# A change to a kernel

A Trainium2 kernel in Tile for eight cores. Each change is traced through the code before it is run; then its result is given, and at the end why.

## The inputs

From the reference program:

~~~python
kernel_name = 'mk_flamingo_gated_d1_seqx_r8_45d129'
~~~

The reference program's inputs, by name, type and shape, before any split over the cores:

~~~text
x: bfloat16 [2, 256, 256]
ctx_512: bfloat16 [2, 512, 64]
g_xattn: bfloat16 [1]
g_ffn: bfloat16 [1]
L0_xattn_Wq: bfloat16 [2048, 256]
L0_xattn_w_kc_q: bfloat16 [16, 128, 192]
L0_xattn_w_kc_kv: bfloat16 [16, 128, 64]
L0_xattn_W_qr: bfloat16 [16, 192, 64]
L0_xattn_W_kr: bfloat16 [16, 64, 64]
L0_xattn_Wo: bfloat16 [256, 2048]
L0_ffn_gate_w: bfloat16 [64, 256]
L0_ffn_gu_w: bfloat16 [64, 128, 256]
L0_ffn_dp_w: bfloat16 [64, 256, 64]
L0_ffn_sh_gate_w: bfloat16 [64, 256]
L0_ffn_sh_up_w: bfloat16 [64, 256]
L0_ffn_sh_down_w: bfloat16 [256, 64]
L0_ffn_sh_gate1_w: bfloat16 [1, 256]
~~~

## The kernel

This version passes the check below.

~~~python
import numpy as np
from concourse import mybir
from concourse.masks import make_identity
AF = mybir.ActivationFunctionType
ALU = mybir.AluOpType
AX = mybir.AxisListType
BF = mybir.dt.bfloat16
F32 = mybir.dt.float32
ALL = ("core_a", "core_b", "hbm")
def input_shard_spec():
    return {
        "x": ("core_a", ("core_b", "hbm"), None),
        "ctx_512": ("core_a", None, None),
        "L0_xattn_Wq": (ALL, None),
        "L0_xattn_w_kc_q": (ALL, None, None),
        "L0_xattn_w_kc_kv": (ALL, None, None),
        "L0_xattn_W_qr": (ALL, None, None),
        "L0_xattn_W_kr": (ALL, None, None),
        "L0_xattn_Wo": (None, ALL),
        "L0_ffn_gu_w": (ALL, None, None),
        "L0_ffn_dp_w": (ALL, None, None),
    }
def rope_table():
    d = np.arange(0, 64, 2, dtype=np.float32)
    inv = 1.0 / 10000.0 ** (d / 64)
    t = np.arange(512, dtype=np.float32)
    fr = t[:, None] * inv[None, :].astype(np.float32)
    sin = np.repeat(np.sin(fr), 2, axis=-1)
    cos = np.repeat(np.cos(fr), 2, axis=-1)
    sin[:, :32] *= -1.0
    tab = np.stack([cos.reshape(128, 4, 64), sin.reshape(128, 4, 64)], axis=1)
    return np.ascontiguousarray(tab.astype(np.float32)).reshape(128, 512)
ENG = mybir.EngineType
def kernel(tc, ins, outs):
    nc = tc.nc
    tab_d = nc.inline_tensor(rope_table(), name="rope_tab")
    with tc.sbuf_pool(name="sb", bufs=1) as sb, tc.psum_pool(name="ps", bufs=1) as ps:
        with tc.manual_schedule(engines={ENG.PE, ENG.DVE, ENG.Activation, ENG.Pool, ENG.SP}):
            body(tc, nc, ins, outs[0], tab_d, sb, ps)
def body(tc, nc, ins, out, tab_d, sb, ps):
    V, A, G, T = nc.vector, nc.scalar, nc.gpsimd, nc.tensor
    mm = T.matmul
    def S(shape, dt, name):
        return sb.tile(shape, dt, name=name)
    cnt = [0]
    def P(tag, shape=(128, 512), dt=F32):
        cnt[0] += 1
        return ps.tile(list(shape), dt, tag=tag, bufs=2, name=f"p{tag}{cnt[0]}")
    x_own = S([64, 256], BF, "x_own")
    ctx = S([128, 4, 64], BF, "ctx")
    tab = S([128, 2, 4, 64], F32, "tab")
    wq = S([128, 2, 256], BF, "wq")
    wkq = S([128, 2, 192], BF, "wkq")
    wkv = S([128, 2, 64], BF, "wkv")
    wqr = S([96, 2, 2, 64], BF, "wqr")
    wkr = S([64, 2, 64], BF, "wkr")
    wo = S([128, 2, 256], BF, "wo")
    s1 = S([128, 256], BF, "s1")
    s2 = S([65, 256], BF, "s2")
    shd = S([128, 2, 64], BF, "shd")
    gw = S([128, 4, 256], BF, "gw")
    uw = S([128, 4, 256], BF, "uw")
    dpw = S([128, 2, 8, 64], BF, "dpw")
    gx = S([128, 2], BF, "gx")
    D1, D2 = nc.sync.dma_start, nc.scalar.dma_start
    D1(out=x_own[:], in_=ins["x"][0])
    D2(out=wkq[:], in_=ins["L0_xattn_w_kc_q"][:].rearrange("h k q -> k h q"))
    D1(out=wq[:], in_=ins["L0_xattn_Wq"][:].rearrange("(h k) d -> k h d", h=2))
    D2(out=wqr[:], in_=ins["L0_xattn_W_qr"][:].rearrange("h (c p) r -> p h c r", c=2))
    A.preload_act_table_set("natural_log_exp_and_others")
    D1(out=ctx[:], in_=ins["ctx_512"][0].rearrange("(p j) d -> p j d", j=4))
    D1(out=wkr[:], in_=ins["L0_xattn_W_kr"][:].rearrange("h d r -> d h r"))
    D1(out=tab[:].rearrange("p a j d -> p (a j d)"), in_=tab_d[:])
    D1(out=wo[:], in_=ins["L0_xattn_Wo"][:].rearrange("(c n) k -> n c k", c=2))
    D1(out=gx[:, 0:1], in_=ins["g_xattn"][:].unsqueeze(0).to_broadcast([128, 1]))
    D1(out=gx[:, 1:2], in_=ins["g_ffn"][:].unsqueeze(0).to_broadcast([128, 1]))
    D1(out=wkv[:], in_=ins["L0_xattn_w_kc_kv"][:].rearrange("h k d -> k h d"))
    gs = ins["L0_ffn_gu_w"][:].rearrange("(q e) i d -> e i q d", e=2)
    for e2 in range(2):
        D1(out=gw[64 * e2:64 * e2 + 64], in_=gs[e2, 0:64])
    for e2 in range(2):
        D1(out=uw[64 * e2:64 * e2 + 64], in_=gs[e2, 64:128])
    for c in range(2):
        D1(out=dpw[:, c], in_=ins["L0_ffn_dp_w"][:, 128 * c:128 * c + 128, :].rearrange("e p i -> p e i"))
    D1(out=s1[0:64, :], in_=ins["L0_ffn_gate_w"][:])
    D1(out=s1[64:128, :], in_=ins["L0_ffn_sh_gate_w"][:])
    D1(out=s2[0:64, :], in_=ins["L0_ffn_sh_up_w"][:])
    D1(out=s2[64:65, :], in_=ins["L0_ffn_sh_gate1_w"][:])
    D1(out=shd[:], in_=ins["L0_ffn_sh_down_w"][:].rearrange("(c p) i -> p c i", c=2))
    ident = S([128, 128], BF, "ident")
    ident2 = S([128, 64], BF, "ident2")
    sel = S([128, 4, 128], BF, "sel")
    selt = S([128, 4, 64], BF, "selt")
    eps = S([128, 1], F32, "eps")
    wtr = S([128, 8, 64], BF, "wtr")
    q0 = S([128, 8, 64], BF, "q0")
    q1 = S([128, 8, 64], BF, "q1")
    ka0 = S([128, 4, 128], BF, "ka0")
    ka1 = S([128, 4, 128], BF, "ka1")
    kv = S([128, 4, 132], BF, "kv")
    dum = S([128, 512], BF, "dum")
    xnT_all = S([128, 8, 2, 64], BF, "xnT_all")
    o_all = S([128, 8, 256], BF, "o_all")
    xn1T_all = S([128, 8, 2, 64], BF, "xn1T_all")
    rec = S([128, 4, 256], BF, "rec")
    fin_all = S([64, 8, 256], BF, "fin_all")
    V.memset(dum[:], 0.0)
    V.memset(eps[:], 1e-5)
    make_identity(nc, ident[:])
    V.memset(q0[64:128], 0.0)
    V.memset(q1[0:64], 0.0)
    pd = P("D")
    for i in range(10):
        mm(pd[:], dum[:, 0:128], dum[:], start=True, stop=True)
    def ln_stats(src, nm):
        st = S([64, 6], F32, nm + "st")
        ag = S([64, 2], F32, nm + "ag")
        lv = S([64, 2], F32, nm + "lv")
        V.bn_stats(st[:], src)
        V.bn_aggr(ag[:], st[:])
        A.activation(lv[:, 0:1], ag[:, 1:2], AF.Ln, bias=eps[0:64])
        A.activation(lv[:, 1:2], lv[:, 0:1], AF.Exp, scale=-0.5)
        xc = S([64, 256], BF, nm + "xc")
        V.tensor_scalar(xc[:], src, ag[:, 0:1], None, op0=ALU.subtract)
        dg = S([64, 64], BF, nm + "dg")
        V.tensor_scalar(dg[:], ident[0:64, 0:64], lv[:, 1:2], None, op0=ALU.mult)
        return xc, dg
    def ln_T(xc, dg, nm):
        pt = P("C", (128, 2, 64))
        for c in range(2):
            mm(pt[:, c], xc[:, 128 * c:128 * c + 128], dg[:], start=True, stop=True)
        xT = S([128, 2, 64], BF, nm + "xT")
        return pt, xT
    with tc.collective(
        replica_groups=[list(range(8))],
        shared_outs=[xnT_all[:], o_all[:], xn1T_all[:], rec[:], fin_all[:], q0[0:64], q1[64:128], wtr[0:8]],
        sems=9,
    ) as cc:
        sems = cc.sems
        bc = cc.remote_dma_broadcast_einops
        G.memset(wtr[:], 0.0)
        G.memset(ka0[64:128], 1.0)
        G.memset(ka1[0:64], 1.0)
        G.memset(kv[:, :, 128:129], 1.0)
        xc, dg = ln_stats(x_own[:], "l1")
        t1 = S([96, 2, 2, 256], BF, "t1")
        pus = []
        for u, tag in enumerate("AABB"):
            h, c = u // 2, u % 2
            pu = P(tag, (96, 256))
            mm(pu[:], wkq[:, h, 96 * c:96 * c + 96], wq[:, h, :], start=True, stop=True)
            pus.append(pu)
        V.tensor_copy(t1[:, 0, 0], pus[0][:])
        A.copy(t1[:, 0, 1], pus[1][:])
        pt, xT = ln_T(xc, dg, "l1")
        V.tensor_copy(xT[:], pt[:])
        bc(xnT_all[:], xT[:], remote_sem=sems[0], repeat="R p c t -> S p R c t")
        V.tensor_copy(t1[:, 1, 0], pus[2][:])
        A.copy(t1[:, 1, 1], pus[3][:])
        pk = P("C", (64, 2, 64), BF)
        for h in range(2):
            T.transpose(pk[:, h], wkr[:, h, :], ident[0:64, 0:64])
        p2 = [P("A", (64, 256)), P("B", (64, 256))]
        t2 = S([64, 2, 256], BF, "t2")
        for h in range(2):
            for c in range(2):
                mm(p2[h][:], wqr[:, h, c, :], t1[:, h, c, :], start=(c == 0), stop=(c == 1))
        wkrT = S([64, 2, 64], BF, "wkrT")
        A.copy(wkrT[:], pk[:])
        V.tensor_copy(t2[:, 0], p2[0][:])
        A.copy(t2[:, 1], p2[1][:])
        p3 = P("D", (128, 2, 2, 64))
        mh = S([128, 2, 128], BF, "mh")
        for h in range(2):
            for c in range(2):
                mm(p3[:, c, h], t2[:, h, 128 * c:128 * c + 128], wkrT[:, h, :], start=True, stop=True)
        A.copy(mh[:].rearrange("p c (h k) -> p c h k", h=2), p3[:])
        r1 = S([128, 4, 64], F32, "r1")
        r2 = S([128, 4, 64], F32, "r2")
        V.tensor_tensor(r1[:], ctx[:], tab[:, 0], op=ALU.mult)
        V.tensor_tensor(r2[:, :, 0:32], ctx[:, :, 32:64], tab[:, 1, :, 0:32], op=ALU.mult)
        V.tensor_tensor(r2[:, :, 32:64], ctx[:, :, 0:32], tab[:, 1, :, 32:64], op=ALU.mult)
        V.tensor_tensor(kv[:, :, 0:64], r1[:], r2[:], op=ALU.add)
        V.tensor_copy(kv[:, :, 64:128], kv[:, :, 0:64])
        cc.wait_inc(sems[0], 16, acquire=[xnT_all[:]])
        pqs = [P("A", (128, 4, 64)), P("B", (128, 4, 64))]
        for k in range(2):
            for c in range(2):
                mm(pqs[k][:], mh[:, c, :], xnT_all[:, 4 * k:4 * k + 4, c, :], start=(c == 0), stop=(c == 1))
        qs = S([128, 8, 64], BF, "qs")
        V.tensor_copy(qs[:, 0:4], pqs[0][:])
        A.copy(qs[:, 4:8], pqs[1][:])
        bc(q0[0:64], qs[0:64], remote_sem=sems[1], rearrange="R p S t -> S p R t")
        bc(q1[64:128], qs[64:128], remote_sem=sems[2], rearrange="R p S t -> S p R t")
        pkv = [P("C", (128, 4, 128), BF), P("D", (128, 4, 128), BF)]
        for j in range(4):
            T.transpose(pkv[0][:, j], kv[:, j, 0:128], ident[:])
        for j in range(4):
            T.transpose(pkv[1][:, j], kv[:, j, 0:128], ident[:])
        V.tensor_copy(ka0[0:64], pkv[0][0:64])
        A.copy(ka1[64:128], pkv[1][64:128])
        ga = S([128, 8], F32, "ga")
        A.activation(ga[:, 0:2], gx[:], AF.Abs)
        A.activation(ga[:, 2:4], ga[:, 0:2], AF.Exp, scale=-2.0)
        A.activation(ga[:, 4:6], gx[:], AF.Sign)
        tg = S([128, 4], F32, "tg")
        V.tensor_scalar(tg[:, 0:2], ga[:, 2:4], -1.0, 1.0, op0=ALU.mult, op1=ALU.add)
        V.tensor_scalar(tg[:, 2:4], ga[:, 2:4], 1.0, None, op0=ALU.add)
        V.reciprocal(tg[:, 2:4], tg[:, 2:4])
        V.tensor_tensor(tg[:, 0:2], tg[:, 0:2], tg[:, 2:4], op=ALU.mult)
        V.tensor_tensor(tg[:, 0:2], tg[:, 0:2], ga[:, 4:6], op=ALU.mult)
        po = P("A", (128, 2, 2, 128), BF)
        for h in range(2):
            for c in range(2):
                T.transpose(po[:, h, c], wo[:, c, 128 * h:128 * h + 128], ident[:])
        woT = S([128, 2, 256], BF, "woT")
        V.tensor_copy(woT[:], po[:].rearrange("p h c n -> p h (c n)"))
        po2 = P("B", (128, 256))
        for h in range(2):
            mm(po2[64 * h:64 * h + 64, :], wkv[:, h, :], woT[:, h, :], start=True, stop=True)
        osb = S([128, 256], BF, "osb")
        A.activation(osb[:], po2[:], AF.Copy, scale=tg[:, 0:1])
        bc(o_all[:], osb[:], remote_sem=sems[3], repeat="R p f -> S p R f")
        V.tensor_tensor(ident2[:], ident[:, 0:64], ident[:, 64:128], op=ALU.add)
        gT = S([128, 4, 2, 128], BF, "gT")
        uT = S([128, 4, 2, 128], BF, "uT")
        dT = S([128, 4, 2, 128], BF, "dT")
        ws = S([128, 2, 193], BF, "ws")
        shdT = S([64, 2, 128], BF, "shdT")
        def prep_gu(src, dst, pp, tag, eng):
            pw = P(tag, (128, 2, 2, 128), BF)
            for p in range(2):
                for c in range(2):
                    T.transpose(pw[:, p, c], src[:, 2 * pp + p, 128 * c:128 * c + 128], ident[:])
            eng(dst[:, 2 * pp:2 * pp + 2], pw[:])
        def prep_d(c, tag, eng):
            pw = P(tag, (128, 4, 128), BF)
            for p in range(4):
                T.transpose(pw[:, p], dpw[:, c, 2 * p:2 * p + 2, :].rearrange("p e i -> p (e i)"), ident[:])
            eng(dT[:, :, c, :], pw[:])
        def prep_s(c, tag, eng):
            pw = P(tag, (128, 2, 128), BF)
            T.transpose(pw[:, 0], s1[:, 128 * c:128 * c + 128], ident[:])
            T.transpose(pw[:, 1, 0:65], s2[:, 128 * c:128 * c + 128], ident[0:65, 0:65])
            eng(ws[:, c], pw[:].rearrange("p a b -> p (a b)")[:, 0:193])
        def prep_sh(tag, eng):
            pw = P(tag, (64, 2, 128), BF)
            for c in range(2):
                T.transpose(pw[:, c], shd[:, c, :], ident[:])
            eng(shdT[:], pw[:])
        prep_gu(gw, gT, 0, "C", V.tensor_copy)
        prep_gu(gw, gT, 1, "D", A.copy)
        prep_gu(uw, uT, 0, "C", V.tensor_copy)
        cc.wait_inc(sems[1], 16, acquire=[q0[0:64]])
        cc.wait_inc(sems[2], 16, acquire=[q1[64:128]])
        nm = S([128, 8], F32, "nm")
        ctxn = S([128, 4, 2, 64], BF, "ctxn")
        ctxT = S([128, 4, 128], BF, "ctxT")
        ex = S([128, 4, 2, 4, 128], BF, "ex")
        px = P("D", (64, 256))
        mm(px[:], ident[0:64, 0:64], x_own[:], start=True, stop=False)
        def scores(r):
            pa = P("A")
            mm(pa[64:128], q0[:, r, :], ka0[:].rearrange("p j l -> p (j l)"), start=True, stop=True)
            mm(pa[0:64], q1[:, r, :], ka1[:].rearrange("p j l -> p (j l)"), start=True, stop=True)
            V.tensor_reduce(nm[:, r:r + 1], pa[:], axis=AX.X, op=ALU.max, negate=True)
        def diag(g):
            rs = slice(2 * g, 2 * g + 2)
            V.tensor_tensor(q0[64:128, rs], ident2[64:128].unsqueeze(1).to_broadcast([64, 2, 64]),
                            nm[64:128, rs].unsqueeze(2).to_broadcast([64, 2, 64]), op=ALU.mult)
            G.tensor_tensor(q1[0:64, rs], ident2[0:64].unsqueeze(1).to_broadcast([64, 2, 64]),
                            nm[0:64, rs].unsqueeze(2).to_broadcast([64, 2, 64]), op=ALU.mult)
        def expo(g):
            for h, (q, ka) in enumerate(((q0, ka0), (q1, ka1))):
                pb = P("B", (128, 4, 128))
                for j in range(4):
                    mm(pb[:, j], ka[:, j, :], q[:, 2 * g:2 * g + 2, :].rearrange("p r t -> p (r t)"), start=True, stop=True)
                A.activation(ex[:, g, h], pb[:], AF.Exp)
        pcs = {}
        def pv(g):
            pc = P("C", (128, 2, 65))
            pcs[g] = pc
            for h in range(2):
                for j in range(4):
                    mm(pc[:, h], ex[:, g, h, j, :], kv[:, j, 64:129], start=(j == 0), stop=(j == 3))
        def norm(g):
            pc = pcs[g]
            ri = S([128, 2], F32, f"ri{g}")
            V.reciprocal(ri[:], pc[:, :, 64])
            V.tensor_tensor(ctxn[:, g], pc[:, :, 0:64], ri[:].unsqueeze(2).to_broadcast([128, 2, 64]), op=ALU.mult)
        def oproj(g):
            pct = P("C", (128, 128), BF)
            T.transpose(pct[:], ctxn[:, g].rearrange("p h d -> p (h d)"), ident[:])
            A.copy(ctxT[:, g], pct[:])
        def oproj2(g):
            for r in (2 * g, 2 * g + 1):
                mm(px[:], ctxT[:, g, 64 * (r % 2):64 * (r % 2) + 64], o_all[:, r, :], start=False, stop=(r == 7))
        scores(0)
        scores(1)
        prep_gu(uw, uT, 1, "C", A.copy)
        diag(0)
        scores(2)
        prep_d(0, "C", A.copy)
        expo(0)
        scores(3)
        diag(1)
        scores(4)
        prep_d(1, "C", A.copy)
        expo(1)
        pv(0)
        scores(5)
        diag(2)
        norm(0)
        scores(6)
        cc.wait_inc(sems[3], 16, acquire=[o_all[:]])
        oproj(0)
        expo(2)
        pv(1)
        scores(7)
        diag(3)
        norm(1)
        oproj2(0)
        oproj(1)
        expo(3)
        oproj2(1)
        pv(2)
        norm(2)
        oproj(2)
        prep_s(0, "A", A.copy)
        oproj2(2)
        pv(3)
        prep_s(1, "A", V.tensor_copy)
        prep_sh("A", A.copy)
        norm(3)
        oproj(3)
        oproj2(3)
        G.memset(sel[:], 0.0)
        for p in range(4):
            G.tensor_copy(
                sel[0:8, p, :].rearrange("p (e i) -> p e i", e=2),
                ident[0:8, 2 * p:2 * p + 2].unsqueeze(2).to_broadcast([8, 2, 64]),
            )
        i16 = S([128, 16], BF, "i16")
        xc2, dg2 = ln_stats(px[:], "l2")
        pt2, xn1T = ln_T(xc2, dg2, "l2")
        V.tensor_copy(xn1T[:], pt2[:])
        bc(xn1T_all[:], xn1T[:], remote_sem=sems[4], repeat="R p c t -> S p R c t")
        pr = P("C", (64, 193))
        for c in range(2):
            mm(pr[:], xn1T[:, c, :], ws[:, c, :], start=(c == 0), stop=(c == 1))
        nmx = S([64, 1], F32, "nmx")
        V.tensor_reduce(nmx[:], pr[:, 0:64], axis=AX.X, op=ALU.max, negate=True)
        le = S([64, 64], F32, "le")
        A.activation(le[:], pr[:, 0:64], AF.Exp, bias=nmx[:])
        A.preload_act_table_set("silu_and_others")
        t8 = S([64, 8], F32, "t8")
        V.max(t8[:], pr[:, 0:64])
        wu = S([64, 64], F32, "wu")
        wsum = S([64, 2], F32, "wsum")
        V.scalar_tensor_tensor(wu[:], pr[:, 0:64], t8[:, 7:8], le[:], op0=ALU.is_ge, op1=ALU.mult, accum_out=wsum[:, 0:1])
        V.reciprocal(wsum[:, 1:2], wsum[:, 0:1])
        wn = S([64, 64], BF, "wn")
        V.tensor_scalar(wn[:], wu[:], wsum[:, 1:2], tg[0:64, 1:2], op0=ALU.mult, op1=ALU.mult)
        pwt = P("D", (64, 64), BF)
        T.transpose(pwt[:], wn[:], ident[0:64, 0:64])
        wts = S([64, 64], BF, "wts")
        V.tensor_copy(wts[:], pwt[:])
        bc(wtr[0:8], wts[:], remote_sem=sems[5], rearrange="R (S e) t -> S e R t", sizes={"S": 8})
        x1 = S([64, 256], F32, "x1")
        V.tensor_copy(x1[:], px[:])
        V.tensor_copy(i16[:], ident[:, 0:16])
        for k in range(1, 8):
            V.tensor_tensor(i16[:], i16[:], ident[:, 16 * k:16 * k + 16], op=ALU.add)
        G.memset(selt[:], 0.0)
        for t in range(4):
            G.tensor_copy(selt[:, t, 16 * t:16 * t + 16], i16[:])
        cc.wait_inc(sems[4], 16, acquire=[xn1T_all[:]])
        def xcols(c, t):
            return xn1T_all[:, :, c, 16 * t:16 * t + 16]
        pds = {}
        its, iws, sgs, pus, wbs, pgs = {}, {}, {}, {}, {}, {}
        def gate(p):
            pg = P("A", (128, 4, 8, 16))
            xv = xn1T_all[:].rearrange("p r c (t i) -> p c t r i", t=4)
            for c in range(2):
                mm(pg[:], gT[:, p, c, :], xv[:, c], start=(c == 0), stop=(c == 1))
            sg = S([128, 512], BF, f"sg{p}")
            A.activation(sg[:], pg[:].rearrange("p t r i -> p (t r i)"), AF.Silu)
            sgs[p] = sg
        def up(p):
            pu = P("B", (128, 4, 8, 16))
            xv = xn1T_all[:].rearrange("p r c (t i) -> p c t r i", t=4)
            for c in range(2):
                mm(pu[:], uT[:, p, c, :], xv[:, c], start=(c == 0), stop=(c == 1))
            it = S([128, 512], BF, f"it{p}")
            V.tensor_tensor(it[:], pu[:].rearrange("p t r i -> p (t r i)"), sgs[p][:], op=ALU.mult)
            its[p] = it
        def wgt(p):
            pwb = P("C", (128, 4, 8, 16))
            mm(pwb[:], sel[:, p, :], wtr[:].rearrange("p r (t i) -> p t r i", t=4), start=True, stop=True)
            wb = S([128, 512], BF, f"wb{p}")
            A.copy(wb[:], pwb[:].rearrange("p t r i -> p (t r i)"))
            iw = S([128, 512], BF, f"iw{p}")
            V.tensor_tensor(iw[:], its[p][:], wb[:], op=ALU.mult)
            iws[p] = iw
        def down(p):
            for k in range(2):
                if p == 0:
                    pds[k] = P("D", (128, 2, 256))
                for t2_ in range(2):
                    t = 2 * k + t2_
                    mm(pds[k][:, t2_], iws[p][:, 128 * t:128 * t + 128], dT[:, p].rearrange("p c n -> p (c n)"),
                       start=(p == 0 and t2_ == 0), stop=(p == 3 and t2_ == 1))
        gate(0)
        up(0)
        gate(1)
        up(1)
        cc.wait_inc(sems[5], 16, acquire=[wtr[0:8]])
        wgt(0)
        gate(2)
        up(2)
        wgt(1)
        gate(3)
        up(3)
        down(0)
        wgt(2)
        down(1)
        wgt(3)
        down(2)
        down(3)
        part = S([128, 4, 256], BF, "part")
        V.tensor_copy(part[:, 0:2], pds[0][:])
        A.copy(part[:, 2:4], pds[1][:])
        bc(rec[:, 0:2], part[:, 0:2], remote_sem=sems[6], rearrange="R (S i) t f -> S (R i) t f", sizes={"S": 8})
        bc(rec[:, 2:4], part[:, 2:4], remote_sem=sems[7], rearrange="R (S i) t f -> S (R i) t f", sizes={"S": 8})
        shs = S([64, 64], BF, "shs")
        A.activation(shs[:], pr[:, 64:128], AF.Silu)
        sm = S([64, 3], F32, "sm")
        A.activation(sm[:, 0:1], pr[:, 192:193], AF.Tanh, scale=0.5)
        shi = S([64, 64], BF, "shi")
        V.tensor_tensor(shi[:], pr[:, 128:192], shs[:], op=ALU.mult)
        psi = P("A", (64, 64), BF)
        T.transpose(psi[:], shi[:], ident[0:64, 0:64])
        shiT = S([64, 64], BF, "shiT")
        V.tensor_copy(shiT[:], psi[:])
        psh = P("B", (64, 256))
        mm(psh[:], shiT[:], shdT[:].rearrange("p c n -> p (c n)"), start=True, stop=True)
        V.tensor_scalar(sm[:, 1:2], sm[:, 0:1], 0.5, 0.5, op0=ALU.mult, op1=ALU.add)
        V.tensor_scalar(sm[:, 2:3], sm[:, 1:2], tg[0:64, 1:2], None, op0=ALU.mult)
        base = S([64, 256], F32, "base")
        V.scalar_tensor_tensor(base[:], psh[:], sm[:, 2:3], x1[:], op0=ALU.mult, op1=ALU.add)
        fin = S([64, 256], BF, "fin")
        pf = P("A", (64, 256))
        for k in range(2):
            cc.wait_inc(sems[6 + k], 16, acquire=[rec[:, 2 * k:2 * k + 2]])
            for t in (2 * k, 2 * k + 1):
                mm(pf[:], selt[:, t, :], rec[:, t, :], start=(t == 0), stop=(t == 3))
        V.tensor_tensor(fin[:], pf[:], base[:], op=ALU.add)
        bc(fin_all[:], fin[:], remote_sem=sems[8], repeat="R p f -> S p R f")
        cc.wait_inc(sems[8], 16, acquire=[fin_all[:]])
    nc.sync.dma_start(out=out[:, :, :].rearrange("b (r t) d -> t (b r) d", t=64), in_=fin_all[:])
~~~

## The check

Each version is built for the chip and then run in the instruction-level simulator with its race detector on. The run must end, and the outputs must be finite and agree with the reference within bounds. A version can fail by a data race, a semaphore race, a deadlock, NaN or inf, wrong values, a read of memory that it has not written, or a refusal by the build. The simulator fills memory that was never written with NaN and refuses most reads of bytes that still belong to an earlier tile. Tile gives a tile its slot at its first write; tiles of one tag take their slots in the order in which the code first writes them, while other ready work may be reordered; a deadlock over slots is found when the kernel is built.

## Change 1, to the kernel above

~~~diff
--- before.py
+++ after.py
@@ -25,11 +25,10 @@
     inv = 1.0 / 10000.0 ** (d / 64)
     t = np.arange(512, dtype=np.float32)
     fr = t[:, None] * inv[None, :].astype(np.float32)
-    sin = np.repeat(np.sin(fr), 2, axis=-1)
-    cos = np.repeat(np.cos(fr), 2, axis=-1)
-    sin[:, :32] *= -1.0
-    tab = np.stack([cos.reshape(128, 4, 64), sin.reshape(128, 4, 64)], axis=1)
-    return np.ascontiguousarray(tab.astype(np.float32)).reshape(128, 512)
+    sin, cos = np.sin(fr), np.cos(fr)
+    sin[:, :16] *= -1.0
+    tab = np.stack([cos.reshape(128, 4, 32), sin.reshape(128, 4, 32)], axis=1)
+    return np.ascontiguousarray(tab.astype(np.float32)).reshape(128, 256)
 ENG = mybir.EngineType
 def kernel(tc, ins, outs):
     nc = tc.nc
@@ -43,12 +42,12 @@
     def S(shape, dt, name):
         return sb.tile(shape, dt, name=name)
     cnt = [0]
-    def P(tag, shape=(128, 512), dt=F32):
+    def P(bank, shape=(128, 512), dt=F32):
         cnt[0] += 1
-        return ps.tile(list(shape), dt, tag=tag, bufs=2, name=f"p{tag}{cnt[0]}")
-    x_own = S([64, 256], BF, "x_own")
+        return ps.tile(list(shape), dt, tag=f"b{bank}", bufs=1, name=f"p{bank}_{cnt[0]}")
+    x_own = S([64, 260], BF, "x_own")
     ctx = S([128, 4, 64], BF, "ctx")
-    tab = S([128, 2, 4, 64], F32, "tab")
+    tab = S([128, 2, 4, 32], F32, "tab")
     wq = S([128, 2, 256], BF, "wq")
     wkq = S([128, 2, 192], BF, "wkq")
     wkv = S([128, 2, 64], BF, "wkv")
@@ -63,18 +62,18 @@
     dpw = S([128, 2, 8, 64], BF, "dpw")
     gx = S([128, 2], BF, "gx")
     D1, D2 = nc.sync.dma_start, nc.scalar.dma_start
-    D1(out=x_own[:], in_=ins["x"][0])
+    A.preload_act_table_set("natural_log_exp_and_others")
+    D1(out=x_own[:, 0:256], in_=ins["x"][0])
+    D2(out=wqr[:], in_=ins["L0_xattn_W_qr"][:].rearrange("h (c p) r -> p h c r", c=2))
+    D1(out=wkr[:], in_=ins["L0_xattn_W_kr"][:].rearrange("h d r -> d h r"))
     D2(out=wkq[:], in_=ins["L0_xattn_w_kc_q"][:].rearrange("h k q -> k h q"))
     D1(out=wq[:], in_=ins["L0_xattn_Wq"][:].rearrange("(h k) d -> k h d", h=2))
-    D2(out=wqr[:], in_=ins["L0_xattn_W_qr"][:].rearrange("h (c p) r -> p h c r", c=2))
-    A.preload_act_table_set("natural_log_exp_and_others")
-    D1(out=ctx[:], in_=ins["ctx_512"][0].rearrange("(p j) d -> p j d", j=4))
-    D1(out=wkr[:], in_=ins["L0_xattn_W_kr"][:].rearrange("h d r -> d h r"))
+    D2(out=ctx[:], in_=ins["ctx_512"][0].rearrange("(p j) d -> p j d", j=4))
     D1(out=tab[:].rearrange("p a j d -> p (a j d)"), in_=tab_d[:])
     D1(out=wo[:], in_=ins["L0_xattn_Wo"][:].rearrange("(c n) k -> n c k", c=2))
+    D1(out=wkv[:], in_=ins["L0_xattn_w_kc_kv"][:].rearrange("h k d -> k h d"))
     D1(out=gx[:, 0:1], in_=ins["g_xattn"][:].unsqueeze(0).to_broadcast([128, 1]))
     D1(out=gx[:, 1:2], in_=ins["g_ffn"][:].unsqueeze(0).to_broadcast([128, 1]))
-    D1(out=wkv[:], in_=ins["L0_xattn_w_kc_kv"][:].rearrange("h k d -> k h d"))
     gs = ins["L0_ffn_gu_w"][:].rearrange("(q e) i d -> e i q d", e=2)
     for e2 in range(2):
         D1(out=gw[64 * e2:64 * e2 + 64], in_=gs[e2, 0:64])
@@ -89,8 +88,10 @@
     D1(out=shd[:], in_=ins["L0_ffn_sh_down_w"][:].rearrange("(c p) i -> p c i", c=2))
     ident = S([128, 128], BF, "ident")
     ident2 = S([128, 64], BF, "ident2")
+    ones = S([128, 128], BF, "ones")
     sel = S([128, 4, 128], BF, "sel")
     selt = S([128, 4, 64], BF, "selt")
+    i16 = S([128, 16], BF, "i16")
     eps = S([128, 1], F32, "eps")
     wtr = S([128, 8, 64], BF, "wtr")
     q0 = S([128, 8, 64], BF, "q0")
@@ -100,37 +101,18 @@
     kv = S([128, 4, 132], BF, "kv")
     dum = S([128, 512], BF, "dum")
     xnT_all = S([128, 8, 2, 64], BF, "xnT_all")
-    o_all = S([128, 8, 256], BF, "o_all")
+    o_all = S([128, 8, 260], BF, "o_all")
     xn1T_all = S([128, 8, 2, 64], BF, "xn1T_all")
     rec = S([128, 4, 256], BF, "rec")
     fin_all = S([64, 8, 256], BF, "fin_all")
     V.memset(dum[:], 0.0)
     V.memset(eps[:], 1e-5)
+    V.memset(x_own[:, 256:260], 0.0)
     make_identity(nc, ident[:])
-    V.memset(q0[64:128], 0.0)
-    V.memset(q1[0:64], 0.0)
-    pd = P("D")
-    for i in range(10):
-        mm(pd[:], dum[:, 0:128], dum[:], start=True, stop=True)
-    def ln_stats(src, nm):
-        st = S([64, 6], F32, nm + "st")
-        ag = S([64, 2], F32, nm + "ag")
-        lv = S([64, 2], F32, nm + "lv")
-        V.bn_stats(st[:], src)
-        V.bn_aggr(ag[:], st[:])
-        A.activation(lv[:, 0:1], ag[:, 1:2], AF.Ln, bias=eps[0:64])
-        A.activation(lv[:, 1:2], lv[:, 0:1], AF.Exp, scale=-0.5)
-        xc = S([64, 256], BF, nm + "xc")
-        V.tensor_scalar(xc[:], src, ag[:, 0:1], None, op0=ALU.subtract)
-        dg = S([64, 64], BF, nm + "dg")
-        V.tensor_scalar(dg[:], ident[0:64, 0:64], lv[:, 1:2], None, op0=ALU.mult)
-        return xc, dg
-    def ln_T(xc, dg, nm):
-        pt = P("C", (128, 2, 64))
-        for c in range(2):
-            mm(pt[:, c], xc[:, 128 * c:128 * c + 128], dg[:], start=True, stop=True)
-        xT = S([128, 2, 64], BF, nm + "xT")
-        return pt, xT
+    def dummy(n, cols=512, bank=7):
+        pd = P(bank)
+        for _ in range(n):
+            mm(pd[:, 0:cols], dum[:, 0:128], dum[:, 0:cols], start=True, stop=True)
     with tc.collective(
         replica_groups=[list(range(8))],
         shared_outs=[xnT_all[:], o_all[:], xn1T_all[:], rec[:], fin_all[:], q0[0:64], q1[64:128], wtr[0:8]],
@@ -138,52 +120,75 @@
     ) as cc:
         sems = cc.sems
         bc = cc.remote_dma_broadcast_einops
-        G.memset(wtr[:], 0.0)
         G.memset(ka0[64:128], 1.0)
         G.memset(ka1[0:64], 1.0)
         G.memset(kv[:, :, 128:129], 1.0)
-        xc, dg = ln_stats(x_own[:], "l1")
-        t1 = S([96, 2, 2, 256], BF, "t1")
-        pus = []
-        for u, tag in enumerate("AABB"):
-            h, c = u // 2, u % 2
-            pu = P(tag, (96, 256))
-            mm(pu[:], wkq[:, h, 96 * c:96 * c + 96], wq[:, h, :], start=True, stop=True)
-            pus.append(pu)
-        V.tensor_copy(t1[:, 0, 0], pus[0][:])
-        A.copy(t1[:, 0, 1], pus[1][:])
-        pt, xT = ln_T(xc, dg, "l1")
+        G.memset(ones[:], 1.0 / 256)
+        dummy(6)
+        st = S([64, 6], F32, "st")
+        ag = S([64, 2], F32, "ag")
+        lv = S([64, 2], F32, "lv")
+        V.bn_stats(st[:], x_own[:, 0:256])
+        V.bn_aggr(ag[:], st[:])
+        A.activation(lv[:, 0:1], ag[:, 1:2], AF.Ln, bias=eps[0:64])
+        A.activation(lv[:, 1:2], lv[:, 0:1], AF.Exp, scale=-0.5)
+        xc = S([64, 256], BF, "xc")
+        V.tensor_scalar(xc[:], x_own[:, 0:256], ag[:, 0:1], None, op0=ALU.subtract)
+        dg = S([64, 64], BF, "dg")
+        V.tensor_scalar(dg[:], ident[0:64, 0:64], lv[:, 1:2], None, op0=ALU.mult)
+        pt = P(6, (128, 2, 64))
+        for c in range(2):
+            mm(pt[:, c], xc[:, 128 * c:128 * c + 128], dg[:], start=True, stop=True)
+        xT = S([128, 2, 64], BF, "xT")
         V.tensor_copy(xT[:], pt[:])
         bc(xnT_all[:], xT[:], remote_sem=sems[0], repeat="R p c t -> S p R c t")
-        V.tensor_copy(t1[:, 1, 0], pus[2][:])
-        A.copy(t1[:, 1, 1], pus[3][:])
-        pk = P("C", (64, 2, 64), BF)
-        for h in range(2):
-            T.transpose(pk[:, h], wkr[:, h, :], ident[0:64, 0:64])
-        p2 = [P("A", (64, 256)), P("B", (64, 256))]
-        t2 = S([64, 2, 256], BF, "t2")
-        for h in range(2):
-            for c in range(2):
-                mm(p2[h][:], wqr[:, h, c, :], t1[:, h, c, :], start=(c == 0), stop=(c == 1))
-        wkrT = S([64, 2, 64], BF, "wkrT")
-        A.copy(wkrT[:], pk[:])
-        V.tensor_copy(t2[:, 0], p2[0][:])
-        A.copy(t2[:, 1], p2[1][:])
-        p3 = P("D", (128, 2, 2, 64))
+        G.tensor_tensor(i16[:], ident[:, 0:16], ident[:, 16:32], op=ALU.add)
+        for k in range(2, 8):
+            G.tensor_tensor(i16[:], i16[:], ident[:, 16 * k:16 * k + 16], op=ALU.add)
+        G.memset(selt[:], 0.0)
+        for t in range(4):
+            G.tensor_copy(selt[:, t, 16 * t:16 * t + 16], i16[:])
+        wT = S([64, 512], BF, "wT")
+        pw = P(2, (64, 512), BF)
+        for h in range(2):
+            for c in range(2):
+                T.transpose(pw[:, 192 * h + 96 * c:192 * h + 96 * c + 96], wqr[:, h, c, :], ident[0:96, 0:96])
+        for h in range(2):
+            T.transpose(pw[:, 384 + 64 * h:448 + 64 * h], wkr[:, h, :], ident[0:64, 0:64])
+        V.tensor_copy(wT[:], pw[:])
+        t1 = S([96, 2, 2, 256], BF, "t1")
+        p1 = [P(0, (96, 2, 256)), P(1, (96, 2, 256))]
+        for h in range(2):
+            for c in range(2):
+                mm(p1[h][:, c], wkq[:, h, 96 * c:96 * c + 96], wq[:, h, :], start=True, stop=True)
+        p2 = P(3, (96, 2, 2, 64))
+        for h in range(2):
+            for c in range(2):
+                mm(p2[:, h, c], wT[:, 192 * h + 96 * c:192 * h + 96 * c + 96], wT[:, 384 + 64 * h:448 + 64 * h], start=True, stop=True)
+        bcw = S([96, 2, 2, 64], BF, "bcw")
+        V.tensor_copy(t1[:, 0], p1[0][:])
+        A.copy(bcw[:], p2[:])
+        A.copy(t1[:, 1], p1[1][:])
+        p3 = P(4, (128, 2, 2, 64))
         mh = S([128, 2, 128], BF, "mh")
         for h in range(2):
             for c in range(2):
-                mm(p3[:, c, h], t2[:, h, 128 * c:128 * c + 128], wkrT[:, h, :], start=True, stop=True)
+                for k in range(2):
+                    mm(p3[:, c, h], t1[:, h, k, 128 * c:128 * c + 128], bcw[:, h, k, :], start=(k == 0), stop=(k == 1))
         A.copy(mh[:].rearrange("p c (h k) -> p c h k", h=2), p3[:])
         r1 = S([128, 4, 64], F32, "r1")
         r2 = S([128, 4, 64], F32, "r2")
-        V.tensor_tensor(r1[:], ctx[:], tab[:, 0], op=ALU.mult)
-        V.tensor_tensor(r2[:, :, 0:32], ctx[:, :, 32:64], tab[:, 1, :, 0:32], op=ALU.mult)
-        V.tensor_tensor(r2[:, :, 32:64], ctx[:, :, 0:32], tab[:, 1, :, 32:64], op=ALU.mult)
+        def pairs(ap):
+            return ap.rearrange("p j (a b) -> p j a b", b=2)
+        def dup(ap, n):
+            return ap.unsqueeze(3).to_broadcast([128, 4, n, 2])
+        V.tensor_tensor(pairs(r1[:]), pairs(ctx[:]), dup(tab[:, 0], 32), op=ALU.mult)
+        V.tensor_tensor(pairs(r2[:, :, 0:32]), pairs(ctx[:, :, 32:64]), dup(tab[:, 1, :, 0:16], 16), op=ALU.mult)
+        V.tensor_tensor(pairs(r2[:, :, 32:64]), pairs(ctx[:, :, 0:32]), dup(tab[:, 1, :, 16:32], 16), op=ALU.mult)
         V.tensor_tensor(kv[:, :, 0:64], r1[:], r2[:], op=ALU.add)
         V.tensor_copy(kv[:, :, 64:128], kv[:, :, 0:64])
         cc.wait_inc(sems[0], 16, acquire=[xnT_all[:]])
-        pqs = [P("A", (128, 4, 64)), P("B", (128, 4, 64))]
+        pqs = [P(0, (128, 4, 64)), P(1, (128, 4, 64))]
         for k in range(2):
             for c in range(2):
                 mm(pqs[k][:], mh[:, c, :], xnT_all[:, 4 * k:4 * k + 4, c, :], start=(c == 0), stop=(c == 1))
@@ -192,93 +197,91 @@
         A.copy(qs[:, 4:8], pqs[1][:])
         bc(q0[0:64], qs[0:64], remote_sem=sems[1], rearrange="R p S t -> S p R t")
         bc(q1[64:128], qs[64:128], remote_sem=sems[2], rearrange="R p S t -> S p R t")
-        pkv = [P("C", (128, 4, 128), BF), P("D", (128, 4, 128), BF)]
-        for j in range(4):
-            T.transpose(pkv[0][:, j], kv[:, j, 0:128], ident[:])
-        for j in range(4):
-            T.transpose(pkv[1][:, j], kv[:, j, 0:128], ident[:])
+        pkv = [P(2, (128, 4, 128), BF), P(3, (128, 4, 128), BF)]
+        for i in range(2):
+            for j in range(4):
+                T.transpose(pkv[i][:, j], kv[:, j, 0:128], ident[:])
         V.tensor_copy(ka0[0:64], pkv[0][0:64])
         A.copy(ka1[64:128], pkv[1][64:128])
         ga = S([128, 8], F32, "ga")
+        tg = S([128, 4], F32, "tg")
         A.activation(ga[:, 0:2], gx[:], AF.Abs)
         A.activation(ga[:, 2:4], ga[:, 0:2], AF.Exp, scale=-2.0)
         A.activation(ga[:, 4:6], gx[:], AF.Sign)
-        tg = S([128, 4], F32, "tg")
-        V.tensor_scalar(tg[:, 0:2], ga[:, 2:4], -1.0, 1.0, op0=ALU.mult, op1=ALU.add)
-        V.tensor_scalar(tg[:, 2:4], ga[:, 2:4], 1.0, None, op0=ALU.add)
-        V.reciprocal(tg[:, 2:4], tg[:, 2:4])
-        V.tensor_tensor(tg[:, 0:2], tg[:, 0:2], tg[:, 2:4], op=ALU.mult)
-        V.tensor_tensor(tg[:, 0:2], tg[:, 0:2], ga[:, 4:6], op=ALU.mult)
-        po = P("A", (128, 2, 2, 128), BF)
+        po = P(5, (128, 2, 2, 128), BF)
         for h in range(2):
             for c in range(2):
                 T.transpose(po[:, h, c], wo[:, c, 128 * h:128 * h + 128], ident[:])
         woT = S([128, 2, 256], BF, "woT")
         V.tensor_copy(woT[:], po[:].rearrange("p h c n -> p h (c n)"))
-        po2 = P("B", (128, 256))
+        po2 = P(6, (128, 256))
         for h in range(2):
             mm(po2[64 * h:64 * h + 64, :], wkv[:, h, :], woT[:, h, :], start=True, stop=True)
-        osb = S([128, 256], BF, "osb")
-        A.activation(osb[:], po2[:], AF.Copy, scale=tg[:, 0:1])
-        bc(o_all[:], osb[:], remote_sem=sems[3], repeat="R p f -> S p R f")
+        V.tensor_scalar(tg[:, 0:2], ga[:, 2:4], -1.0, 1.0, op0=ALU.mult, op1=ALU.add)
+        V.tensor_scalar(tg[:, 2:4], ga[:, 2:4], 1.0, None, op0=ALU.add)
         V.tensor_tensor(ident2[:], ident[:, 0:64], ident[:, 64:128], op=ALU.add)
+        V.reciprocal(tg[:, 2:4], tg[:, 2:4])
         gT = S([128, 4, 2, 128], BF, "gT")
         uT = S([128, 4, 2, 128], BF, "uT")
         dT = S([128, 4, 2, 128], BF, "dT")
         ws = S([128, 2, 193], BF, "ws")
         shdT = S([64, 2, 128], BF, "shdT")
-        def prep_gu(src, dst, pp, tag, eng):
-            pw = P(tag, (128, 2, 2, 128), BF)
+        def prep_gu(src, dst, pp, bank, eng):
+            pw = P(bank, (128, 2, 2, 128), BF)
             for p in range(2):
                 for c in range(2):
                     T.transpose(pw[:, p, c], src[:, 2 * pp + p, 128 * c:128 * c + 128], ident[:])
             eng(dst[:, 2 * pp:2 * pp + 2], pw[:])
-        def prep_d(c, tag, eng):
-            pw = P(tag, (128, 4, 128), BF)
+        def prep_d(c, bank, eng):
+            pw = P(bank, (128, 4, 128), BF)
             for p in range(4):
                 T.transpose(pw[:, p], dpw[:, c, 2 * p:2 * p + 2, :].rearrange("p e i -> p (e i)"), ident[:])
             eng(dT[:, :, c, :], pw[:])
-        def prep_s(c, tag, eng):
-            pw = P(tag, (128, 2, 128), BF)
+        def prep_s(c, bank, eng):
+            pw = P(bank, (128, 2, 128), BF)
             T.transpose(pw[:, 0], s1[:, 128 * c:128 * c + 128], ident[:])
             T.transpose(pw[:, 1, 0:65], s2[:, 128 * c:128 * c + 128], ident[0:65, 0:65])
             eng(ws[:, c], pw[:].rearrange("p a b -> p (a b)")[:, 0:193])
-        def prep_sh(tag, eng):
-            pw = P(tag, (64, 2, 128), BF)
+        def prep_sh(bank, eng):
+            pw = P(bank, (64, 2, 128), BF)
             for c in range(2):
                 T.transpose(pw[:, c], shd[:, c, :], ident[:])
             eng(shdT[:], pw[:])
-        prep_gu(gw, gT, 0, "C", V.tensor_copy)
-        prep_gu(gw, gT, 1, "D", A.copy)
-        prep_gu(uw, uT, 0, "C", V.tensor_copy)
+        ost = S([128, 6], F32, "ost")
+        oag = S([128, 2], F32, "oag")
+        omt = S([128, 2], F32, "omt")
+        osb = S([128, 260], BF, "osb")
+        V.memset(osb[:, 256:260], 0.0)
+        V.tensor_tensor(tg[:, 0:2], tg[:, 0:2], tg[:, 2:4], op=ALU.mult)
+        V.bn_stats(ost[:], po2[:])
+        V.tensor_tensor(tg[:, 0:2], tg[:, 0:2], ga[:, 4:6], op=ALU.mult)
+        V.bn_aggr(oag[:], ost[:])
         cc.wait_inc(sems[1], 16, acquire=[q0[0:64]])
         cc.wait_inc(sems[2], 16, acquire=[q1[64:128]])
         nm = S([128, 8], F32, "nm")
         ctxn = S([128, 4, 2, 64], BF, "ctxn")
         ctxT = S([128, 4, 128], BF, "ctxT")
         ex = S([128, 4, 2, 4, 128], BF, "ex")
-        px = P("D", (64, 256))
-        mm(px[:], ident[0:64, 0:64], x_own[:], start=True, stop=False)
         def scores(r):
-            pa = P("A")
-            mm(pa[64:128], q0[:, r, :], ka0[:].rearrange("p j l -> p (j l)"), start=True, stop=True)
-            mm(pa[0:64], q1[:, r, :], ka1[:].rearrange("p j l -> p (j l)"), start=True, stop=True)
+            pa = P(r % 3)
+            mm(pa[64:128], q0[0:64, r, :], ka0[0:64].rearrange("p j l -> p (j l)"), start=True, stop=True)
+            mm(pa[0:64], q1[64:128, r, :], ka1[64:128].rearrange("p j l -> p (j l)"), start=True, stop=True)
             V.tensor_reduce(nm[:, r:r + 1], pa[:], axis=AX.X, op=ALU.max, negate=True)
         def diag(g):
             rs = slice(2 * g, 2 * g + 2)
-            V.tensor_tensor(q0[64:128, rs], ident2[64:128].unsqueeze(1).to_broadcast([64, 2, 64]),
-                            nm[64:128, rs].unsqueeze(2).to_broadcast([64, 2, 64]), op=ALU.mult)
+            for r in (2 * g, 2 * g + 1):
+                A.activation(q0[64:128, r], ident2[64:128], AF.Copy, scale=nm[64:128, r:r + 1])
             G.tensor_tensor(q1[0:64, rs], ident2[0:64].unsqueeze(1).to_broadcast([64, 2, 64]),
                             nm[0:64, rs].unsqueeze(2).to_broadcast([64, 2, 64]), op=ALU.mult)
         def expo(g):
             for h, (q, ka) in enumerate(((q0, ka0), (q1, ka1))):
-                pb = P("B", (128, 4, 128))
+                pb = P(3 + h, (128, 4, 128))
                 for j in range(4):
                     mm(pb[:, j], ka[:, j, :], q[:, 2 * g:2 * g + 2, :].rearrange("p r t -> p (r t)"), start=True, stop=True)
                 A.activation(ex[:, g, h], pb[:], AF.Exp)
         pcs = {}
         def pv(g):
-            pc = P("C", (128, 2, 65))
+            pc = P(5, (128, 2, 65))
             pcs[g] = pc
             for h in range(2):
                 for j in range(4):
@@ -288,64 +291,87 @@
             ri = S([128, 2], F32, f"ri{g}")
             V.reciprocal(ri[:], pc[:, :, 64])
             V.tensor_tensor(ctxn[:, g], pc[:, :, 0:64], ri[:].unsqueeze(2).to_broadcast([128, 2, 64]), op=ALU.mult)
-        def oproj(g):
-            pct = P("C", (128, 128), BF)
+        def oproj(g, eng=None):
+            pct = P(6, (128, 128), BF)
             T.transpose(pct[:], ctxn[:, g].rearrange("p h d -> p (h d)"), ident[:])
-            A.copy(ctxT[:, g], pct[:])
+            (eng or A.copy)(ctxT[:, g], pct[:])
+        pxT = None
+        def cols(r):
+            return ctxT[:, r // 2, 64 * (r % 2):64 * (r % 2) + 64]
         def oproj2(g):
             for r in (2 * g, 2 * g + 1):
-                mm(px[:], ctxT[:, g, 64 * (r % 2):64 * (r % 2) + 64], o_all[:, r, :], start=False, stop=(r == 7))
+                for c in range(2):
+                    mm(pxT[:, c], o_all[:, r, 128 * c:128 * c + 128], cols(r), start=False, stop=(r == 7 and c == 1))
         scores(0)
         scores(1)
-        prep_gu(uw, uT, 1, "C", A.copy)
+        A.activation(omt[:, 0:1], oag[:, 0:1], AF.Copy, scale=tg[:, 0:1])
+        A.activation(omt[:, 1:2], omt[:, 0:1], AF.Copy, scale=-1.0)
+        A.activation(osb[:, 0:256], po2[:], AF.Identity, scale=tg[:, 0:1], bias=omt[:, 1:2])
+        A.copy(osb[:, 256:257], omt[:, 0:1])
+        bc(o_all[:], osb[:], remote_sem=sems[3], repeat="R p f -> S p R f")
+        prep_gu(gw, gT, 0, 5, A.copy)
+        scores(2)
         diag(0)
-        scores(2)
-        prep_d(0, "C", A.copy)
+        pxT = P(7, (128, 2, 64))
+        for c in range(2):
+            mm(pxT[:, c], xc[:, 128 * c:128 * c + 128], ident[0:64, 0:64], start=(c == 0), stop=False)
         expo(0)
         scores(3)
         diag(1)
         scores(4)
-        prep_d(1, "C", A.copy)
         expo(1)
         pv(0)
         scores(5)
+        norm(0)
         diag(2)
-        norm(0)
         scores(6)
         cc.wait_inc(sems[3], 16, acquire=[o_all[:]])
-        oproj(0)
         expo(2)
         pv(1)
         scores(7)
+        norm(1)
+        oproj(0)
         diag(3)
-        norm(1)
+        oproj(1)
         oproj2(0)
-        oproj(1)
         expo(3)
+        pv(2)
+        prep_s(0, 0, V.tensor_copy)
+        norm(2)
+        prep_s(1, 1, V.tensor_copy)
         oproj2(1)
-        pv(2)
-        norm(2)
-        oproj(2)
-        prep_s(0, "A", A.copy)
+        oproj(2, V.tensor_copy)
+        prep_sh(2, V.tensor_copy)
+        pv(3)
         oproj2(2)
-        pv(3)
-        prep_s(1, "A", V.tensor_copy)
-        prep_sh("A", A.copy)
         norm(3)
-        oproj(3)
+        prep_gu(gw, gT, 1, 0, A.copy)
+        prep_gu(uw, uT, 0, 1, A.copy)
+        oproj(3, V.tensor_copy)
         oproj2(3)
+        sq = S([128, 2, 64], BF, "sq")
+        A.activation(sq[:], pxT[:], AF.Square)
+        pvr = P(5, (128, 64))
+        for c in range(2):
+            mm(pvr[:], ones[:], sq[:, c], start=(c == 0), stop=(c == 1))
+        lv2 = S([128, 2, 64], F32, "lv2")
+        A.activation(lv2[:, 0], pvr[:], AF.Ln, bias=eps[:])
+        A.activation(lv2[:, 1], lv2[:, 0], AF.Exp, scale=-0.5)
+        xn1T = S([128, 2, 64], BF, "xn1T")
+        V.tensor_tensor(xn1T[:], pxT[:], lv2[:, 1].unsqueeze(1).to_broadcast([128, 2, 64]), op=ALU.mult)
+        bc(xn1T_all[:], xn1T[:], remote_sem=sems[4], repeat="R p c t -> S p R c t")
+        G.memset(wtr[:], 0.0)
         G.memset(sel[:], 0.0)
         for p in range(4):
             G.tensor_copy(
                 sel[0:8, p, :].rearrange("p (e i) -> p e i", e=2),
                 ident[0:8, 2 * p:2 * p + 2].unsqueeze(2).to_broadcast([8, 2, 64]),
             )
-        i16 = S([128, 16], BF, "i16")
-        xc2, dg2 = ln_stats(px[:], "l2")
-        pt2, xn1T = ln_T(xc2, dg2, "l2")
-        V.tensor_copy(xn1T[:], pt2[:])
-        bc(xn1T_all[:], xn1T[:], remote_sem=sems[4], repeat="R p c t -> S p R c t")
-        pr = P("C", (64, 193))
+        px = P(6, (64, 257))
+        mm(px[:], ident[0:64, 0:64], x_own[:, 0:257], start=True, stop=False)
+        for r in range(4):
+            mm(px[:], cols(r), o_all[:, r, 0:257], start=False, stop=False)
+        pr = P(5, (64, 193))
         for c in range(2):
             mm(pr[:], xn1T[:, c, :], ws[:, c, :], start=(c == 0), stop=(c == 1))
         nmx = S([64, 1], F32, "nmx")
@@ -361,96 +387,88 @@
         V.reciprocal(wsum[:, 1:2], wsum[:, 0:1])
         wn = S([64, 64], BF, "wn")
         V.tensor_scalar(wn[:], wu[:], wsum[:, 1:2], tg[0:64, 1:2], op0=ALU.mult, op1=ALU.mult)
-        pwt = P("D", (64, 64), BF)
+        for r in range(4, 8):
+            mm(px[:], cols(r), o_all[:, r, 0:257], start=False, stop=(r == 7))
+        prep_gu(uw, uT, 1, 1, V.tensor_copy)
+        pwt = P(0, (64, 64), BF)
         T.transpose(pwt[:], wn[:], ident[0:64, 0:64])
         wts = S([64, 64], BF, "wts")
         V.tensor_copy(wts[:], pwt[:])
         bc(wtr[0:8], wts[:], remote_sem=sems[5], rearrange="R (S e) t -> S e R t", sizes={"S": 8})
+        prep_d(0, 3, V.tensor_copy)
+        xm = S([64, 1], F32, "xm")
+        V.tensor_copy(xm[:], px[:, 256:257])
         x1 = S([64, 256], F32, "x1")
-        V.tensor_copy(x1[:], px[:])
-        V.tensor_copy(i16[:], ident[:, 0:16])
-        for k in range(1, 8):
-            V.tensor_tensor(i16[:], i16[:], ident[:, 16 * k:16 * k + 16], op=ALU.add)
-        G.memset(selt[:], 0.0)
-        for t in range(4):
-            G.tensor_copy(selt[:, t, 16 * t:16 * t + 16], i16[:])
+        V.tensor_scalar(x1[:], px[:, 0:256], xm[:], None, op0=ALU.add)
         cc.wait_inc(sems[4], 16, acquire=[xn1T_all[:]])
-        def xcols(c, t):
-            return xn1T_all[:, :, c, 16 * t:16 * t + 16]
-        pds = {}
-        its, iws, sgs, pus, wbs, pgs = {}, {}, {}, {}, {}, {}
-        def gate(p):
-            pg = P("A", (128, 4, 8, 16))
-            xv = xn1T_all[:].rearrange("p r c (t i) -> p c t r i", t=4)
+        xv = xn1T_all[:].rearrange("p r c (t i) -> p c t r i", t=4)
+        wv = wtr[:].rearrange("p r (t i) -> p t r i", t=4)
+        pds = [P(6, (128, 2, 256)), P(7, (128, 2, 256))]
+        its, iws, sgs = {}, {}, {}
+        def gate(p, bank):
+            pg = P(bank, (128, 4, 8, 16))
             for c in range(2):
                 mm(pg[:], gT[:, p, c, :], xv[:, c], start=(c == 0), stop=(c == 1))
-            sg = S([128, 512], BF, f"sg{p}")
-            A.activation(sg[:], pg[:].rearrange("p t r i -> p (t r i)"), AF.Silu)
-            sgs[p] = sg
-        def up(p):
-            pu = P("B", (128, 4, 8, 16))
-            xv = xn1T_all[:].rearrange("p r c (t i) -> p c t r i", t=4)
+            sgs[p] = S([128, 512], BF, f"sg{p}")
+            A.activation(sgs[p][:], pg[:].rearrange("p t r i -> p (t r i)"), AF.Silu)
+        def up(p, bank):
+            pu = P(bank, (128, 4, 8, 16))
             for c in range(2):
                 mm(pu[:], uT[:, p, c, :], xv[:, c], start=(c == 0), stop=(c == 1))
-            it = S([128, 512], BF, f"it{p}")
-            V.tensor_tensor(it[:], pu[:].rearrange("p t r i -> p (t r i)"), sgs[p][:], op=ALU.mult)
-            its[p] = it
-        def wgt(p):
-            pwb = P("C", (128, 4, 8, 16))
-            mm(pwb[:], sel[:, p, :], wtr[:].rearrange("p r (t i) -> p t r i", t=4), start=True, stop=True)
+            its[p] = S([128, 512], BF, f"it{p}")
+            V.tensor_tensor(its[p][:], pu[:].rearrange("p t r i -> p (t r i)"), sgs[p][:], op=ALU.mult)
+        def wgt(p, bank):
+            pwb = P(bank, (128, 4, 8, 16))
+            mm(pwb[:], sel[:, p, :], wv, start=True, stop=True)
             wb = S([128, 512], BF, f"wb{p}")
             A.copy(wb[:], pwb[:].rearrange("p t r i -> p (t r i)"))
-            iw = S([128, 512], BF, f"iw{p}")
-            V.tensor_tensor(iw[:], its[p][:], wb[:], op=ALU.mult)
-            iws[p] = iw
+            iws[p] = S([128, 512], BF, f"iw{p}")
+            V.tensor_tensor(iws[p][:], its[p][:], wb[:], op=ALU.mult)
         def down(p):
-            for k in range(2):
-                if p == 0:
-                    pds[k] = P("D", (128, 2, 256))
-                for t2_ in range(2):
-                    t = 2 * k + t2_
-                    mm(pds[k][:, t2_], iws[p][:, 128 * t:128 * t + 128], dT[:, p].rearrange("p c n -> p (c n)"),
-                       start=(p == 0 and t2_ == 0), stop=(p == 3 and t2_ == 1))
-        gate(0)
-        up(0)
-        gate(1)
-        up(1)
+            for t in range(4):
+                mm(pds[t // 2][:, t % 2], iws[p][:, 128 * t:128 * t + 128], dT[:, p].rearrange("p c n -> p (c n)"),
+                   start=(p == 0 and t % 2 == 0), stop=(p == 3 and t % 2 == 1))
+        gate(0, 0)
+        up(0, 1)
+        gate(1, 2)
+        shs = S([64, 64], BF, "shs")
+        A.activation(shs[:], pr[:, 64:128], AF.Silu)
+        sm = S([64, 3], F32, "sm")
+        A.activation(sm[:, 0:1], pr[:, 192:193], AF.Tanh, scale=0.5)
+        up(1, 4)
+        shi = S([64, 64], BF, "shi")
+        V.tensor_tensor(shi[:], pr[:, 128:192], shs[:], op=ALU.mult)
+        prep_d(1, 3, A.copy)
         cc.wait_inc(sems[5], 16, acquire=[wtr[0:8]])
-        wgt(0)
-        gate(2)
-        up(2)
-        wgt(1)
-        gate(3)
-        up(3)
+        wgt(0, 0)
+        gate(2, 2)
+        up(2, 1)
+        wgt(1, 3)
+        gate(3, 0)
+        up(3, 4)
         down(0)
-        wgt(2)
+        wgt(2, 2)
         down(1)
-        wgt(3)
+        wgt(3, 3)
         down(2)
+        psi = P(5, (64, 64), BF)
+        T.transpose(psi[:], shi[:], ident[0:64, 0:64])
+        shiT = S([64, 64], BF, "shiT")
+        V.tensor_copy(shiT[:], psi[:])
         down(3)
         part = S([128, 4, 256], BF, "part")
         V.tensor_copy(part[:, 0:2], pds[0][:])
         A.copy(part[:, 2:4], pds[1][:])
         bc(rec[:, 0:2], part[:, 0:2], remote_sem=sems[6], rearrange="R (S i) t f -> S (R i) t f", sizes={"S": 8})
         bc(rec[:, 2:4], part[:, 2:4], remote_sem=sems[7], rearrange="R (S i) t f -> S (R i) t f", sizes={"S": 8})
-        shs = S([64, 64], BF, "shs")
-        A.activation(shs[:], pr[:, 64:128], AF.Silu)
-        sm = S([64, 3], F32, "sm")
-        A.activation(sm[:, 0:1], pr[:, 192:193], AF.Tanh, scale=0.5)
-        shi = S([64, 64], BF, "shi")
-        V.tensor_tensor(shi[:], pr[:, 128:192], shs[:], op=ALU.mult)
-        psi = P("A", (64, 64), BF)
-        T.transpose(psi[:], shi[:], ident[0:64, 0:64])
-        shiT = S([64, 64], BF, "shiT")
-        V.tensor_copy(shiT[:], psi[:])
-        psh = P("B", (64, 256))
+        psh = P(5, (64, 256))
         mm(psh[:], shiT[:], shdT[:].rearrange("p c n -> p (c n)"), start=True, stop=True)
         V.tensor_scalar(sm[:, 1:2], sm[:, 0:1], 0.5, 0.5, op0=ALU.mult, op1=ALU.add)
         V.tensor_scalar(sm[:, 2:3], sm[:, 1:2], tg[0:64, 1:2], None, op0=ALU.mult)
         base = S([64, 256], F32, "base")
         V.scalar_tensor_tensor(base[:], psh[:], sm[:, 2:3], x1[:], op0=ALU.mult, op1=ALU.add)
         fin = S([64, 256], BF, "fin")
-        pf = P("A", (64, 256))
+        pf = P(0, (64, 256))
         for k in range(2):
             cc.wait_inc(sems[6 + k], 16, acquire=[rec[:, 2 * k:2 * k + 2]])
             for t in (2 * k, 2 * k + 1):
~~~

### Trace

1. The diff in order.
 - `rope_table`, `tab`: 64 columns become 32, inline tensor [128,256].
 - `P`: tags `b0`..`b7`, `bufs=1`, replacing four tags of two.
 - `x_own` and `o_all` widen to 260 columns; the loads are reordered.
 - `ones` and an earlier `i16` are added; the memsets of `q0[64:128]` and `q1[0:64]` go.
 - Setup: `G.memset(wtr[:], 0.0)` leaves the head of the collective; `i16` and `selt` move to Pool; `wT`, `p1`, `p2`, `bcw`, `p3` are rewritten.
 - `osb` is centred and carries a mean column.
 - `scores` contracts over 64 rows; half of `diag` moves to ScalarE.
 - `pxT`, `sq`, `pvr`, `lv2` replace the second `ln_stats`; `G.memset(wtr[:], 0.0)` reappears after the `sems[4]` broadcast.
 - `px` gains column 256; the expert phase and tail get explicit banks.

2. Rope. The old `np.repeat(..., 2)` duplicated each value over a pair. Now `dup(tab[:, 0], 32)` is [128,4,32,2] with step 0 last. The old sign covered 32 of 64 columns, which is 16 pairs; `sin[:, :16]` is the same. The r2 halves use pairs 0..15 and 16..31. Equal values.

3. Does a one-slot bank make a cycle? Each tag is run in code order.
 - b0: p1, pqs, scores 0, 3, 6, prep_s, prep_gu, pwt, gate(0), wgt(0), gate(3), pf.
 - b1: p1, pqs, scores 1, 4, 7, prep_s, two prep_gu, up(0), up(2).
 - b2: pw, pkv, scores 2, 5, prep_sh, gate(1), gate(2), wgt(2).
 - b3: p2, pkv, expo, prep_d twice, wgt(1), wgt(3).
 - b4: p3, expo, up(1), up(3).
 - b5: po, prep_gu, pv 0..3, pvr, pr, psi, psh. norm(0) precedes pv(1), norm(1) precedes pv(2), norm(2) precedes pv(3); the last reads of `pr`, by `shi` and `sm`, precede `psi`.
 - b6: pt, po2, pct 0..3, px, pds[0]. `osb` reads po2 before oproj(0), and `x1` reads px before down(0).
 - b7: pd, pxT, pds[1]. `xn1T` reads pxT long before down(0).
 Every last read stands before the next first write, so no slot waits on a later line. Eight tags of one bank fill PSUM exactly.

4. Query and key product. `wT` holds wqr transposed at 0..383 and wkr transposed at 384..511. `p2[h,c]` is wqr·wkr^T [96,64], and `p3` sums over k of t1^T·bcw. This equals the old t2^T·wkrT. Groups in p3 run one after another, each closed before the next `start`. The pw slices begin on 4-byte boundaries with even lengths, as the Trainium skill's PSUM page wants of 2-byte transposes.

5. Layer norm two. `osb` is po2·g − mean·g, with column 256 = mean·g. `pxT` starts from centred `xc` and adds centred rows, so its columns have mean zero; `ones` = 1/256 gives the variance over 256 features. `px` takes raw x plus centred rows, column 256 collects the means, and `x1` adds that back. `start=(c == 0)` clears the bank once; c=1 finds clear bits and overwrites. `V.memset(x_own[:, 256:260])` and `V.memset(osb[:, 256:260])` write the tails before they are read. Values agree.

6. The removed q memsets. Who reads rows 64..127 of `q0` first? `scores` now reads `q0[0:64]` and `q1[64:128]` only, and `expo` reads all rows after `diag(g)`. diag(0) follows scores 0 and 1, diag(1) follows 2 and 3, diag(3) follows 7. Row 64+t of `ident2` has its one at t, so the ScalarE product is the same diagonal. No unwritten byte is read.

7. The two score matmuls. The first uses rows 0..63 and writes `pa[64:128]`; the second uses rows 64..127 and writes `pa[0:64]`, in one bank. Can they collide? The vendor guide cited on the Trainium skill's PSUM page says different row tiles cannot access one bank at once, while the measured collision is per bank and quadrant. These outputs occupy quadrants 2,3 and 0,1. By the measured rule they are apart; by the vendor sentence they are not.

8. `G.memset(wtr[:], 0.0)`. It covers `wtr[0:8]`, a shared output that every peer writes with `bc(wtr[0:8], wts[:], remote_sem=sems[5], ...)`. In the old text it was the first Pool work in the collective, ahead of this core's sends on `sems[0]`..`sems[3]`, all of which a peer waits for before sending weights. Now it follows the send on `sems[4]`. What does a peer wait for before sending `wts`? Its waits are `sems[0]`, `sems[1]`, `sems[2]`, `sems[3]`; `cc.wait_inc(sems[4], ...)` stands after its `bc(wtr...)`. Core X sends `osb` well before its memset, so core Y may pass `sems[3]`, route, and write X's rows 0..7 while X's memset has not run. Local order on X binds the memset only before X's own `bc` and its wait on `sems[5]`. No printed increment from X after its memset is awaited by Y before Y's write. A readiness signal per broadcast, emitted by the builder, would close this; the printed lines do not show one, and `shared_outs` is given once at entry.

9. Remaining places. `wtr` rows 8..127 are zeroed before `wgt` reads them. `dT`, `gT`, `uT` are filled for both halves before down(0), gate(2), up(2). Pool touches SBUF only, for `i16` and `selt`. VectorE instructions on PSUM have one PSUM tensor input each. `pxT` is assigned in `body` before oproj2 is called.

10. Weighing. Arithmetic, slots and first writes hold. The riskiest access is the late memset of a region that peers write, unordered with their writes on the printed semaphores; the row tiles in one bank come second and are of the same class. A hidden handshake at each broadcast would let the version through. The forecast is a race.

Verdict before the run: it fails with a data race (chance of passing: 42 in 100).

### Result

The version failed with a data race.

~~~text
concourse.bass_interp.WorkerRaceCondition: Worker process crashed during simulation: 1 (exit code 1), 2 (exit code 1), 3 (exit code 1), 4 (exit code 1), 6 (exit code 1), 8 (exit code 1)
Worker 1 raised bass_rust.RaceCondition: Multi-core race on wtr_148: prior op issued by core 0, current op issued by core 5 (detected on core 0)
WRITE(wtr_148) without proper synchronization with prior op WRITE(wtr_148) which is core 0 Pool instruction #28, but this WRITE is only synchronized with core 0 Pool instructions through #19.
Prior Instruction I-534 :  PL Memset out=[dt.bfloat16@wtr_148_set:[[512, 128], [1, 512]]] mode=Const constant=0  layer=timed_kernel
Current Instruction I-576 :  PL RemoteDMABroadcastHostgenTriggerAnt wait:S[DVE_88]>=56 out=[dt.bfloat16@wtr_148_set:[[512, 8], [1, 512]]] in=[dt.bfloat16@wts_574_set:[[64, 64], [1, 64]]] contiguous_bytes=128 remote_sem=106 remote_sem_name=collective_5_88 local_sem_update=SyncUpdate(sync_type='semaphore', id=124, ant_name='DMAHOSTGEN2_88', update_mode='sem-add-imm', update_value=16, update_reg=None) src_stride_d=2097152 src_stride_i=262144 src_stride_j=0 dst_stride_s=128 dst_stride_i=262144 dst_stride_j=0 dim_i=8 dim_j=1 dst_shared=False cce=0 cce_dtype=0 replica_group_size=8 port_peer_only=Fal [cut]
Prior Instruction Traceback:
File "kernel.py", line 38, in kernel
body(tc, nc, ins, outs[0], tab_d, sb, ps)
File "kernel.py", line 363, in body
G.memset(wtr[:], 0.0)
Current Instruction Traceback:
File "kernel.py", line 38, in kernel
body(tc, nc, ins, outs[0], tab_d, sb, ps)
File "kernel.py", line 397, in body
bc(wtr[0:8], wts[:], remote_sem=sems[5], rearrange="R (S e) t -> S e R t", sizes={"S": 8})
~~~

## Trying a fix

Step 8 found this fault: core 0's `G.memset(wtr[:], 0.0)`, Pool #28, races core 5's `bc(wtr[0:8], ...)`, which is synchronized only through core 0's Pool #19. A repair needs the memset ahead of sends that peers await; the collective's head precedes all.

~~~diff
--- before.py
+++ after.py
@@ -121,4 +121,5 @@
         sems = cc.sems
         bc = cc.remote_dma_broadcast_einops
+        G.memset(wtr[:], 0.0)
         G.memset(ka0[64:128], 1.0)
         G.memset(ka1[0:64], 1.0)
@@ -361,5 +362,4 @@
         V.tensor_tensor(xn1T[:], pxT[:], lv2[:, 1].unsqueeze(1).to_broadcast([128, 2, 64]), op=ALU.mult)
         bc(xn1T_all[:], xn1T[:], remote_sem=sems[4], repeat="R p c t -> S p R c t")
-        G.memset(wtr[:], 0.0)
         G.memset(sel[:], 0.0)
         for p in range(4):
~~~

The first kernel had it there. No tile or count changes. Core 5 had already reached its weight broadcast, so the remaining risk is a second fault in the expert phase or tail; the bank orders there read as sound. Chance of passing: 88 in 100.

The patched version passed the check.

The run confirms that the memset at the collective's head removes the reported race, and the expert phase and tail show no second fault; the patched version was not run on a chip. It cures the fault by restoring the missing order. It gives up only the memset's later place; the rest of the change stays. The two hunks are one move, tested together. The printed code shows no other local clear of rows that peers push into.

## Why change 1 failed

Before the change, the pushes of `xnT_all`, the queries and `osb` followed the clear. The same order is missing on a chip; whether weights are lost there depends on timing, which is not shown.

The trace in hindsight. The forecast of a race was right, and step 8 decided it. It left open a "readiness signal per broadcast" from the builder, whose lines are not printed. The message settles that doubt: no signal covered the memset.

Step 7's possible bank conflict was not reported. The two score matmuls stand unchanged in the patched version, so the simulator accepts them; that settles nothing about the chip. The slot, first-write and arithmetic steps 2 to 6 concern lines that the patch leaves alone, and its pass agrees with them. Step 1 is wrong that `selt` moves to Pool: its memset and copies were on Pool already and only stand earlier, while `i16` does move from VectorE.

To carry over. When a local clear of a buffer that peers push into is added or moved, check that each peer's write is ordered after it, for example by needing something sent once the clear is known complete; a wait on the receiving core orders that core's later uses and does not protect a clear that stands before it.
